# A change to a kernel

A Trainium2 kernel in raw Bass. Each change is traced through the code before it is run; then its result is given, and at the end why.

## The inputs

From the reference program:

~~~python
kernel_name = 'mk_xattn_ffn_d1_seqx_r2_27e98e'
~~~

The reference program's inputs, by name, type and shape:

~~~text
x: float32 [1, 4096, 512]
ctx_1024: float32 [1, 3202, 512]
L0_xattn_Wq: float32 [512, 512]
L0_xattn_bq: float32 [512]
L0_xattn_Wk: float32 [512, 512]
L0_xattn_bk: float32 [512]
L0_xattn_Wv: float32 [512, 512]
L0_xattn_bv: float32 [512]
L0_xattn_Wo: float32 [512, 512]
L0_xattn_bo: float32 [512]
L0_ffn_W_experts: float32 [8, 512, 512]
L0_ffn_b_experts: float32 [8, 512]
L0_ffn_W_router: float32 [8, 512]
L0_ffn_b_router: float32 [8]
~~~

## The kernel

This version passes the check below. Parts that the changes do not touch are left out, as marked.

~~~python
from contextlib import ExitStack
import concourse.bass as bass
from concourse import mybir
F32 = mybir.dt.float32
F32R = mybir.dt.float32r
U32 = mybir.dt.uint32
ROW = 516
RSTD_AT, SHIFT_AT, MIX_AT = 512, 513, 514
I32 = mybir.dt.int32
ALU = mybir.AluOpType
ACT = mybir.ActivationFunctionType
AX = mybir.AxisListType
ds = bass.ds
P = 128
CH = 512
EPS = 1e-5
HEADS, DH = 16, 32
HG = P // DH
WIDEST = 30.0
SLACK = 1.02
S_RING = 3
# ... lines 22 to 24 left out
REST_PAIR = 36
REST_AT = 22
REST_KEYS_AT = 9
# ... lines 28 to 34 stand in the diff
    S = ctxT.shape[1]
    KT = D // P
    NG = HEADS // HG
    NC = L // CH
    NSC = -(-S // CH)
    NT = -(-S // P)
    SP_ = NT * P
    LAST = S - (NT - 1) * P
    NE = br.shape[0]
    SCALE = float(DH) ** -0.5
    TPC = CH // P
    def dram(name, shape, dt):
        return nc.dram_tensor(name, shape, dt, kind="Internal").ap()
    kh_d = dram("kh_scratch", [P, NG, SP_], F32)
    kl_d = dram("kl_scratch", [P, NG, SP_], F32)
    v_d = dram("v_scratch", [P, NT, D], F32)
    qh_d = dram("qh_scratch", [P, NG, L], F32)
    ql_d = dram("ql_scratch", [P, NG, L], F32)
    shift_d = dram("shift_scratch", [HG, NG, L], F32)
    o_d = dram("o_scratch", [HEADS, P, KT, 2 * P], F32)
    table = dram("token_rows", [L, 2 * ROW], F32)
    ctx = ExitStack()
    with ctx:
        def sb(name, shape, dt, where=None):
            return (where or ctx).enter_context(nc.sbuf_tensor(name, shape, dt))
        def sem(name):
            return ctx.enter_context(nc.semaphore(name))
        psum = ctx.enter_context(nc.psum_tensor("psum", [P, 8, CH], F32))
        ident = sb("ident", [P, P], F32)
        ident_ready = sem("ident_ready")
        unbounded = sb("unbounded", [1, 1], I32)
        until_slots = ExitStack()
        q_st = [until_slots.enter_context(nc.sbuf_tensor("q_st0", [P, HG, CH], F32R, side="right"))]
        q_in = [sem(f"q_in{b}") for b in range(2)]
# ... lines 69 to 71 left out
        wr = sb("wr", [P, KT, NE], F32)
        bo_pair = sb("bo_pair", [P, D + P], F32R)
        br_all = sb("br_all", [P, NE], F32)
        small_in = sem("small_in")
        wo_in = sem("wo_in")
# ... lines 77 to 81 left out
        last = last_results(sb, sem, dram, shared_rows, o_d, o_stored)
        q_st.append(until_slots.enter_context(nc.sbuf_tensor("q_st1", [P, HG, CH], F32R, side="right")))
# ... lines 84 to 87 left out
        table_filled = sem("table_filled")
        attention(nc, ExitStack(), sb, sem, psum, unbounded, locals())
# ... lines 90 to 96 stand in the diff
            return sb0(name, shape, dt, mem)
        w_raw = [sb(f"w_raw_{n}", [P, KT, D], F32) for n in "kvq"]
# ... lines 99 to 116 left out
        squares = sb("squares", [P, NG, CH], F32R)
        of_head = sb("of_head", [P, NG, P], F32R)
        k_norms = sb("k_norms", [P, NSC], F32)
        q_norms = sb("q_norms", [P, NC], F32)
        k_norm = sb("k_norm", [P, 1], F32)
# ... lines 122 to 132 stand in the diff
        w_lo_ready = sem("w_lo_ready")
        wq_lo_ready = sem("wq_lo_ready")
# ... lines 135 to 156 left out
        x_lo = sem("x_lo")
        q_mm = sem("q_mm")
# ... lines 159 to 165 stand in the diff
        k_summed = sem("k_summed")
        q_summed = sem("q_summed")
        k_searched = sem("k_searched")
# ... lines 169 to 179 stand in the diff
        places = TPC // per_place
        pairs = (NSC - 1) // 2
        assert NSC % 2 == 1 and NC % 2 == 0 and HG * NG * NC == P
        K_SUM_BANK, Q_SUM_BANK = 0, 3
        LN_STEPS = TPC + 5
        half = NG // 2
# ... lines 186 to 192 left out
        def ahead(c, n):
            return not isinstance(c, int) or c + n < NC
        with nc.Block() as block:
            @block.sync
            def _(sp):
# ... lines 198 to 254 left out
                next_x(NC - 1, 1)
                for c in range(NC - 4, NC):
# ... lines 257 to 266 stand in the diff
                    sp.wait_ge(q_stored[b], 32 * (NC // 2))
            @block.gpsimd
# ... lines 269 to 295 left out
            def _(act):
# ... lines 297 to 345 left out
                def q_chunk(c, b, i):
# ... lines 347 to 349 left out
                    q_split(c, b, i, range(half, NG - 1))
                    if ahead(c, 2):
# ... lines 352 to 361 stand in the diff
                    dve.wait_ge(w_hi_ready, n + 1)
# ... lines 363 to 383 left out
                for k in range(KT):
                    last = k == KT - 1
                    for wanted, now, ready in ((2 * k + 1, w_hi_ready, w_lo_ready), (2 * k + 2, c_hi, c_lo)):
                        dve.wait_ge(now if last else first_hi, 1 if last else wanted)
# ... lines 388 to 394 stand in the diff
                        dve.memset(of_head[h * DH:(h + 1) * DH, j, HG * j + h:HG * j + h + 1].bitcast(F32), 1.0).then_inc(selector, 1)
# ... lines 396 to 410 left out
                    def step(ins, wait=True):
                        n[0] += 1
                        ins.then_inc(ln_step, 1)
                        if wait:
                            dve.wait_ge(ln_step, base + n[0])
# ... lines 416 to 464 left out
                dve.wait_ge(q_searched, NC)
                dve.tensor_reduce(k_norm[:], k_norms[:], AX.X, ALU.max).then_inc(fold, 1)
                dve.tensor_reduce(q_norm[:], q_norms[:], AX.X, ALU.max).then_inc(fold, 1)
# ... lines 468 to 482 stand in the diff
                    terms = [(k, a, b) for k in range(KT) for a, b in ((0, 0), (0, 1), (1, 0))]
                    for q, (k, a, b) in enumerate(terms):
                        mm = pe.matmul(psum[0:m, bank, 0:n], lhs[a](k), rhs[b](k), start=q == 0, stop=q == len(terms) - 1)
                    return mm
                def sum_squares(c, bank, w, squared, summed):
                    pe.wait_ge(squared, (c + 1) * NG)
                    for j in range(NG):
                        mm = pe.matmul(psum[:, bank, 0:w], of_head[:, j, :], squares[:, j, 0:w], start=j == 0, stop=j == NG - 1)
# ... lines 491 to 507 left out
                for k in range(KT):
# ... lines 509 to 515 left out
                    for j in range(NG):
                        terms = ((w_hi, a_hi), (w_hi, a_lo), (w_lo, a_hi))
                        for n, (W, A) in enumerate(terms):
                            mm = pe.matmul(psum[:, j, :], W[0][:, k, j * P:(j + 1) * P], A[0][:, k, :],
                                           start=k == 0 and n == 0, stop=last and n == len(terms) - 1)
                        if last:
# ... lines 522 to 528 stand in the diff
                    v_products(i * 2 + 1, 1, CH)
                    k_products(i * 2 + 2, 0, w_next)
                with pe.Fori(0, pairs - 1) as i:
# ... lines 532 to 558 left out
                def q_chunk(c, b, i):
# ... lines 560 to 564 left out
                    q_products(c, b, range(half, NG))
                q_chunks(pe, q_chunk)
                pe.wait_ge(q_searched, NC - 1)
# ... lines 568 to 575 stand in the diff
    spread_inv = sb("spread_inv", [P, CH // DH], F32)
# ... lines 577 to 583 left out
    o_left = sem("o_left")
# ... lines 585 to 596 stand in the diff
    part = q_st[i % 2][:, 2:4].rearrange("p h n -> p (h n)").rearrange("p (a k r) -> p a k r", a=2, r=P)
    return part[:, 0], part[:, 1]
def load_attended(eng, g, head):
    eng.dma_start(attended(g["q_st"], head).bitcast(F32), g["o_d"][head].rearrange("p k (u r) -> p k u r", u=2)).then_inc(g["o_in"][head % 2], 16)
# ... lines 601 to 608 left out
    dve.tensor_tensor(lo, attended(g["q_st"], i // 2)[:, :, i % 2, :].bitcast(F32), hi.bitcast(F32), ALU.subtract).then_inc(g["attended_low"], 1)
def project_rows(pe, psum, g, i, bank):
    hi, lo = attended_parts(g["q_st"], i)
    NG, wo_hi, wo_lo = g["NG"], g["wo_hi"], g["wo_lo"]
    pe.wait_ge(g["attended_low"], i + 1)
    terms = [(j, A, W) for j in range(NG) for A, W in ((hi, wo_hi), (hi, wo_lo), (lo, wo_hi))]
    bo, picks = g["bo_pair"][:, 0:g["D"]], g["bo_pair"][:, g["D"]:]
    pe.matmul(psum[:, bank, :], picks, bo, start=True, stop=False)
    for t, (j, A, W) in enumerate(terms):
        mm = pe.matmul(psum[:, bank, :], A[:, j, :], W[:, j, :], start=False, stop=t == len(terms) - 1)
    mm.then_inc(g["wo_mm"], 1)
def store_result(eng, a, j, c):
    place = a["o_d"].rearrange("n (a d) k r -> n d a k r", d=DH)
    b, k = c % 2, c // 2
    for h in range(HG):
        eng.dma_start(place[ds(j * HG + h, 1), :, 2 * b:2 * b + 2, ds(k, 1), :].rearrange("o d a x r -> (o d) a (x r)"),
                      a["o_sb"][c % 2][h * DH:(h + 1) * DH, :].rearrange("p (a r) -> p a r", a=2)).then_inc(a["o_stored"], 16)
# ... lines 626 to 644 left out
def attention(nc, mem, sb0, sem, psum, unbounded, g):
    S, SP_, NG, NC, NT, LAST, SCALE, D = (g[n] for n in "S SP_ NG NC NT LAST SCALE D".split())
    kh_d, kl_d, v_d, qh_d, ql_d, shift_d = (g[n] for n in "kh_d kl_d v_d qh_d ql_d shift_d".split())
    NIT = NG * NC
    NT = NT - 1
# ... lines 650 to 659 stand in the diff
    STORES = HG * 16
# ... lines 661 to 672 stand in the diff
        rest_mask = sb("rest_mask", [REST_ROWS, P], F32)
        rest_probs = sb("rest_probs", [REST_ROWS, CH], F32)
        rest_split = sb("rest_split", [REST_ROWS, CH], F32R)
# ... lines 676 to 678 left out
        wo_raw = even_sums[1]
# ... lines 680 to 682 left out
        neg = sb("neg", [P, HG, TPC], F32R)
        cuts = [0, *PIECE_ENDS, NT]
        pieces = [(a, b - a) for a, b in zip(cuts, cuts[1:])]
# ... lines 686 to 692 stand in the diff
        rest_used = sem("rest_used")
        ma_k_in = sem("ma_k_in")
        ma_q_in = sem("ma_q_in")
        ma_mm = sem("ma_mm")
        ma_max = sem("ma_max")
# ... lines 698 to 700 left out
        q_in = g["q_in"]
        k_in = [sem(f"k_in{b}") for b in range(2)]
        v_in = [sem(f"v_in{b}") for b in range(2)]
        odd_summed = sem("odd_summed")
        s_ready = sem("s_ready")
        exp_done = sem("exp_done")
        pv_done = sem("pv_done")
        added = sem("added")
        sums_ready, sums_copied, o_final, o_left = (results[n] for n in "sums_ready sums_copied o_final o_left".split())
        small_in, wo_in, wo_hi_ready, wo_lo_ready, o_stored = (
            g[n] for n in "small_in wo_in wo_hi_ready wo_lo_ready o_stored".split())
# ... lines 712 to 720 stand in the diff
            return n + (n >= REST_PAIR)
        def pair(n):
            return divmod(n - (n > REST_PAIR), 2)
        adds = NT - 2
# ... lines 725 to 729 left out
        def arrivals(j, n):
# ... lines 731 to 749 stand in the diff
                def divide(it):
                    spread_sums(pool, results, it)
                    broadcast_inverses(pool, results, it)
                for it in range(NIT - 1):
                    divide(it)
                    if it == 1:
                        pool.wait_ge(bo_high_ready, 1)
# ... lines 757 to 762 stand in the diff
                        load_k(sp, j, 0, S, ma_k_in)
                        with sp.Fori(0, NC) as c:
                            sp.wait_ge(ma_mm, j * (NC * TPC * HG * 2) + c * (TPC * HG * 2))
                            load_queries(sp, g, 0, j * NC + c, ma_q_in)
                            sp.wait_ge(ma_neg, j * NC + c + 1)
                            for h in range(HG):
# ... lines 769 to 833 stand in the diff
                sp.wait_ge(g["table_filled"], 32)
# ... lines 835 to 847 left out
                def step(it):
                    first = isinstance(it, int) and it == 0
                    for n in range(NP):
                        if n == FETCH_AT and not first:
                            fetch(it - 1)
                        if n == SUMS_COPY_AT and not first:
                            copy_sums(it - 1)
                        if n == FIRST_HIGH_AT and it == NIT - 1:
                            split_attended_high(act, g, 0)
                        t, half = pair(n)
                        slot = n % S_RING
                        if first and n == NP // 3:
                            act.wait_ge(wo_in, 16 * (3 * HG + 1))
                            act.activation(wo_hi, wo_raw[:], ACT.Copy).then_inc(wo_hi_ready, 1)
                            act.wait_ge(rest_v_stage, 3)
                            act.activation(rest_v[:], rest_raw[:], ACT.Copy).then_inc(rest_v_stage, 1)
                        if it == 1 and n == NP // 3:
                            act.wait_ge(small_in, 48)
                            act.activation(bo_pair[:, 0:D], bo_raw[:], ACT.Copy).then_inc(bo_high_ready, 1)
                        if n == REST_PAIR + 2:
                            act.wait_ge(exp_done, it * NP + (REST_PAIR + 1))
                            if not first:
                                act.wait_ge(rest_used, it)
                            act.activation(rest_split[:], rest_probs[:], ACT.Copy).then_inc(rest_high, 1)
                        act.wait_ge(s_ready, it * NP + (n + 1))
                        if n == REST_PAIR:
                            if not first:
                                act.wait_ge(rest_ready, it)
                            nc.scalar.activation(rest_probs[:], psum[0:REST_ROWS, 2 * slot, :], ACT.Exp, scale=SCALE).then_inc(exp_done, 1)
                            continue
                        if half == 0:
                            if it * NT + t >= P_RING:
                                was, u = divmod(it * NT + t - P_RING, NT)
                                act.wait_ge(pv_done, was * NT + u + 1)
                                act.wait_ge(added, was * adds + add_of(u) + 1)
                        nc.scalar.activation(probs[:, p_slot(it, t), 2 * half:2 * half + 2, :],
                                             psum[:, 2 * slot:2 * slot + 2, :], ACT.Exp, scale=SCALE).then_inc(exp_done, 1)
# ... lines 885 to 889 left out
            def _(dve):
                dve.memset(rest_raw[:], 0.0).then_inc(filled, 1)
# ... lines 892 to 898 stand in the diff
                                      ident[o:o + REST, o:o + REST:2].unsqueeze(2).to_broadcast([REST, HG, DH]),
                                      ident[o:o + REST, o + 1:o + REST:2].unsqueeze(2).to_broadcast([REST, HG, DH]), ALU.add).then_inc(rest_v_stage, 1)
                dve.wait_ge(rest_v_stage, 2)
                dve.tensor_copy(rest_ones[:], rest_mask[:]).then_inc(rest_v_stage, 1)
                with dve.If(dve.value_load(unbounded[0:1, 0:1], min_val=0, max_val=1) == 1):
                    with dve.Fori(0, NIT) as it:
                        k = 0
                        for t in range(TPC):
                            for h in range(HG):
                                for half in range(2):
# ... lines 909 to 911 left out
                                    dve.tensor_reduce(mx[:, t, h, half:half + 1],
                                                      psum[:, 4 * half:8, :].rearrange("p b n -> p (b n)")[:, 0:w], AX.X, ALU.max).then_inc(ma_max, 1)
                        dve.wait_ge(ma_max, (it + 1) * (TPC * HG * 2))
                        dve.tensor_tensor(mxx[:], mx[:, :, :, 0].rearrange("p t h -> p h t"), mx[:, :, :, 1].rearrange("p t h -> p h t"),
                                          ALU.max).then_inc(ma_fold, 1)
# ... lines 917 to 925 stand in the diff
                    dve.wait_ge(exp_done, it * NP + place(t, 1) + 1)
# ... lines 927 to 930 left out
                    if k > 1:
                        dve.wait_ge(added, it * adds + k - 1)
                    a = probs[:, p_slot(it, k)] if k < 2 else into[:]
                    nc.vector.tensor_tensor(into[:], a, probs[:, p_slot(it, t)], ALU.add).then_inc(added, 1)
                def step(it):
# ... lines 936 to 947 stand in the diff
                                              rest_split[DH:DH + REST, :].bitcast(F32), ALU.subtract).then_inc(rest_ready, 1)
                        if k == REST_LOW_AT and it == 0:
                            dve.wait_ge(rest_v_stage, 4)
                            dve.tensor_tensor(rest_v[2 * DH:], rest_raw[2 * DH:], rest_v[2 * DH:].bitcast(F32), ALU.subtract).then_inc(rest_v_stage, 1)
                        add(it, k)
                        if it > 0:
                            if k == INVERT_AT:
                                invert_sums(dve, results, it - 1)
                            if k == NORMALISE_AT:
                                normalise(dve, results, it - 1)
                        if k == FIRST_LOW_AT and it == NIT - 1:
                            split_attended_low(dve, g, 0)
# ... lines 960 to 962 left out
                    step(it)
# ... lines 964 to 1018 stand in the diff
                        pe.wait_ge(rest_v_stage, 5)
                    nc.tensor.matmul(psum[:, O_BANK, :], rest_v[:, it // NC, :], rest_split[:], start=False, stop=False)
                    pe.wait_ge(sums_copied, it)
                    nc.tensor.matmul(psum[:, SUM_BANK, :], rest_ones[:], rest_split[:], start=True, stop=False).then_inc(rest_used, 1)
                def over_keys(bank, lhs, rhs, start, stop):
                    for h in range(HG):
                        mm = nc.tensor.matmul(psum[h * DH:(h + 1) * DH, bank, :], lhs(h), rhs(h), start=start, stop=stop)
# ... lines 1026 to 1036 left out
                def sum_odd(it):
                    pe.wait_ge(added, it * adds + last_odd_add + 1)
                    over_keys(SUM_BANK, lambda h: ones[:], lambda h: odd_sums[:, h, :], False, False).then_inc(odd_summed, 1)
# ... lines 1040 to 1055 stand in the diff
                        if t == ODD_SUMS_AT and it > 0:
# ... lines 1057 to 1064 stand in the diff
                sum_odd(NIT - 1)
                sum_even(NIT - 1)
def routed_experts(nc, sb, sem, psum, ident, g):
    L, D, KT, NE = (g[n] for n in "L D KT NE".split())
    NTL = L // P
    K = 2
    NS = (L + NE * (P - 1)) // P
    table = g["table"]
# ... lines 1073 to 1075 left out
    before = sb("picked_before", [P, NTL + 1, K, NE], F32R)
# ... lines 1077 to 1090 left out
def route_tokens(nc, mem, sb0, sem, psum, ident, g, h):
    D, KT, NG, NE = (g[n] for n in "D KT NG NE".split())
    x, WeT, wr, br_all = (g[n] for n in "x WeT wr br_all".split())
    small_in, results, psum_sums = g["small_in"], g["last"], psum[:, 7, :]
    LAST = (HEADS // HG) * (g["L"] // CH) - 1
    STORES = HG * 16
    NTL, K, table, we_hi, we_lo, picked, before, mix = (h[n] for n in "NTL K table we_hi we_lo picked before mix".split())
# ... lines 1098 to 1102 left out
    ROUTE, SHARE, SCALE, CHOOSE, COUNT, EXPS, WEIGHTS = 6, 7, 5, 8, 10, 10, 11
    STEPS = (NGR - 1) * G4 + WEIGHTS + 1
    WO_BANKS, T_BANK, PART_BANK, R_BANK = 4, 4, 6, 7
# ... lines 1106 to 1109 left out
        def sb(name, shape, dt):
            return sb0(name, shape, dt, mem)
        we_raw = [sb(f"we_raw{b}", [P, D], F32) for b in range(RING)]
        xb = [sb(f"xb{b}", [P, D], F32) for b in range(RING)]
        rows = [sb(f"rows{b}", [P, G4, ROW], F32) for b in range(2)]
# ... lines 1115 to 1119 left out
        fold = sb("fold", [P, NE], F32)
# ... lines 1121 to 1261 left out
                def step(ins):
                    n[0] += 1
                    ins.then_inc(chain, 1)
                    dve.wait_ge(chain, n[0])
# ... lines 1266 to 1417 left out
def mix_experts(nc, mem, sb0, sem, psum, ident, g, h):
    D, KT, NE, L, out = (g[n] for n in "D KT NE L out".split())
    NTL, K, NS, table, we_hi, we_lo, picked, before, mix = (h[n] for n in "NTL K NS table we_hi we_lo picked before mix".split())
# ... lines 1421 to 1428 left out
    RANK_BANK, COUNT_BANK, PLACE_BANK, T_BANK = 0, 1, 2, 4
# ... lines 1430 to 1435 left out
        def sb(name, shape, dt):
            return sb0(name, shape, dt, mem)
# ... lines 1438 to 1460 left out
        place = xs[0].rearrange("p (i k e) -> p i k e", k=K, e=NE)
# ... lines 1462 to 1574 left out
                def step(ins):
                    c[0] += 1
                    ins.then_inc(chain, 1)
                    dve.wait_ge(chain, c[0])
# ... lines 1579 to 1746 left out
~~~

## The check

Each version is built for the chip and then run in the instruction-level simulator with its race detector on. The run must end, and the outputs must be finite and agree with the reference within bounds. A version can fail by a data race, a semaphore race, a deadlock, NaN or inf, wrong values, a read of memory that it has not written, or a refusal by the build. The simulator fills memory that was never written with NaN and refuses most reads of bytes that still belong to an earlier tile.

## Change 1, to the kernel above

~~~diff
--- before.py
+++ after.py
@@ -28,7 +28,9 @@
 REST_LOW_AT = 17
 SUMS_COPY_AT, INVERT_AT, NORMALISE_AT = 16, 9, 13
 FIRST_HIGH_AT, FIRST_LOW_AT = 40, 21
-LEAD = 7
+AHEAD_TILES = 2
+SHIFT_PART = 2
+TERMS = ((0, 0), (0, 1), (1, 0))
 PIECE_ENDS = (1, 4, 7, 10, 13, 16, 19, 22)
 def build_program(nc, x, ctxT, Wq, bq, Wk, bk, Wv, bv, Wo, bo, WeT, be, WrT, br, out):
     L, D = x.shape
@@ -90,7 +92,7 @@
         routed_experts(nc, sb, sem, psum, ident, locals())
 def projections(nc, mem, sb0, sem, psum, ident, ident_ready, unbounded, g):
     L, D, S, KT, NG, NC, NSC, NT, LAST, TPC = (g[n] for n in "L D S KT NG NC NSC NT LAST TPC".split())
-    x, ctxT, kh_d, kl_d, v_d, qh_d, ql_d, shift_d, SCALE = (g[n] for n in "x ctxT kh_d kl_d v_d qh_d ql_d shift_d SCALE".split())
+    x, ctxT, kh_d, kl_d, v_d, qh_d, ql_d, SCALE = (g[n] for n in "x ctxT kh_d kl_d v_d qh_d ql_d SCALE".split())
     last_w = S - (NSC - 1) * CH
     with mem:
         def sb(name, shape, dt):
@@ -122,11 +124,7 @@
         q_norm = sb("q_norm", [P, 1], F32)
         norms = sb("norms", [P, 1], F32)
         widest = sb("widest", [1, 1], F32)
-        bound = sb("bound", [1, 1], F32)
         too_wide = sb("too_wide", [1, 1], F32)
-        ones_row = sb("ones_row", [1, P], F32)
-        neg_bound = sb("neg_bound", [1, CH], F32)
-        neg_rows = squares[:, 0, :]
         w_in = {n: sem(f"w_in_{'kvq'[n]}") for n in (1, 2)}
         bias_in = sem("bias_in")
         w_hi_ready = sem("w_hi_ready")
@@ -159,7 +157,6 @@
         q_hi = sem("q_hi")
         q_lo = sem("q_lo")
         q_stored = [sem(f"q_stored{b}") for b in range(2)]
-        shift_stored = sem("shift_stored")
         selector = sem("selector")
         k_squared = sem("k_squared")
         q_squared = sem("q_squared")
@@ -169,11 +166,6 @@
         q_searched = sem("q_searched")
         fold = sem("fold")
         norms_turned = sem("norms_turned")
-        widest_ready = sem("widest_ready")
-        bound_ready = sem("bound_ready")
-        neg_ready = sem("neg_bound_ready")
-        neg_spread = sem("neg_bound_spread")
-        neg_rows_ready = sem("neg_rows_ready")
         ctx_v = ctxT.rearrange("(k p) s -> p k s", p=P)
         x_v = x.rearrange("(u p s) d -> p s u d", p=P, s=HEADS)
         per_place = L // HEADS // P
@@ -257,10 +249,6 @@
                     store_q(c, c % 2)
                 sp.wait_ge(q_stored[0], 32)
                 load_queries(sp, g, 0, 0, g["q_in"][0])
-                sp.wait_ge(neg_rows_ready, 1)
-                sp.dma_start(shift_d.rearrange("g j (c n) -> (g j c) n", n=CH), neg_rows.bitcast(F32)).then_inc(shift_stored, 16)
-                sp.wait_ge(shift_stored, 16)
-                load_shift(sp, g, 0, 0, g["q_in"][0])
                 for b in range(2):
                     sp.wait_ge(k_stored[b], 32 * ((NSC + 1 - b) // 2))
                     sp.wait_ge(v_stored[b], 16 * ((NSC + 1 - b) // 2 + (1 - b)))
@@ -352,10 +340,6 @@
                         x_stats(c + 2)
                     q_split(c, b, i, range(NG - 1, NG))
                 q_chunks(act, q_chunk)
-                act.wait_ge(widest_ready, 1)
-                act.activation(bound[:], widest[:], ACT.Sqrt, scale=SLACK).then_inc(bound_ready, 1)
-                act.wait_ge(neg_spread, 1)
-                act.activation(neg_rows, psum[:, Q_SUM_BANK, :], ACT.Copy).then_inc(neg_rows_ready, 1)
             @block.vector
             def _(dve):
                 def w_low(n):
@@ -388,7 +372,6 @@
                         raw_k, hi_k, lo_k = (w_raw[0], w_hi[0], w_lo[0]) if ready is w_lo_ready else (raw[0], a_hi[0], a_lo[0])
                         dve.tensor_tensor(lo_k[:, k, :], raw_k[:, k, :], hi_k[:, k, :].bitcast(F32), ALU.subtract).then_inc(ready if last else first_lo, 1)
                 dve.memset(of_head[:].bitcast(F32), 0.0).then_inc(selector, 1)
-                dve.memset(ones_row[:], 1.0).then_inc(selector, 1)
                 dve.wait_ge(selector, 1)
                 for j in range(NG):
                     for h in range(HG):
@@ -468,15 +451,14 @@
                 dve.wait_ge(fold, 2)
                 dve.tensor_tensor(norms[:], k_norm[:], q_norm[:], ALU.mult).then_inc(fold, 1)
                 dve.wait_ge(norms_turned, 1)
-                dve.tensor_reduce(widest[:], psum[0:1, K_SUM_BANK, 0:P], AX.X, ALU.max).then_inc(widest_ready, 1)
-                dve.wait_ge(bound_ready, 1)
-                dve.tensor_scalar(neg_bound[:], ones_row[:, 0:1].to_broadcast([1, CH]), bound[:], -1.0, ALU.mult, ALU.mult).then_inc(neg_ready, 1)
-                dve.tensor_scalar(too_wide[:], bound[:], WIDEST / SCALE, None, ALU.is_le).then_inc(fold, 1)
+                dve.tensor_reduce(widest[:], psum[0:1, K_SUM_BANK, 0:P], AX.X, ALU.max).then_inc(fold, 1)
                 dve.wait_ge(fold, 4)
+                dve.tensor_scalar(too_wide[:], widest[:], (WIDEST / SCALE) ** 2 / SLACK, None, ALU.is_le).then_inc(fold, 1)
+                dve.wait_ge(fold, 5)
                 dve.tensor_scalar(too_wide[:], too_wide[:], -1.0, 1.0, ALU.mult, ALU.add).then_inc(fold, 1)
-                dve.wait_ge(fold, 5)
+                dve.wait_ge(fold, 6)
                 dve.tensor_copy(unbounded[:], too_wide[:]).then_inc(fold, 1)
-                dve.wait_ge(fold, 6)
+                dve.wait_ge(fold, 7)
             @block.tensor
             def _(pe):
                 def products(bank, m, n, lhs, rhs):
@@ -522,7 +504,7 @@
                             mm.then_inc(k_mm, 1)
                 pe.wait_ge(w_hi_ready, 2)
                 pe.wait_ge(w_lo_ready, 2)
-                pe.wait_ge(selector, 2 + HEADS)
+                pe.wait_ge(selector, 1 + HEADS)
                 def ctx_pair(i, w_next):
                     v_products(i * 2, 0, CH)
                     k_products(i * 2 + 1, 1, CH)
@@ -568,8 +550,6 @@
                 sum_squares(NC - 1, Q_SUM_BANK, CH, q_squared, q_summed)
                 pe.wait_ge(fold, 3)
                 pe.transpose(psum[0:1, K_SUM_BANK, 0:P], norms[:], ident[:]).then_inc(norms_turned, 1)
-                pe.wait_ge(neg_ready, 1)
-                pe.matmul(psum[:, Q_SUM_BANK, :], ones_row[:], neg_bound[:], start=True, stop=True).then_inc(neg_spread, 1)
 def last_results(sb, sem, dram, shared_rows, o_d, o_stored):
     recip, o_sb = shared_rows[:, 0, :], [shared_rows[:, 1 + b, :] for b in range(2)]
     spread = sb("spread", [P, CH // DH], F32)
@@ -585,12 +565,11 @@
     o_final = sem("o_final")
     return locals()
 def load_queries(sp, g, b, it, count):
-    for r, src in enumerate((g["qh_d"], g["ql_d"], g["qh_d"])):
-        sp.dma_start(g["q_st"][b][r * DH:(r + 1) * DH, :, :].bitcast(F32),
-                     src.rearrange("(h d) j l -> d h (j l)", d=DH)[:, :, ds(it * CH, CH)]).then_inc(count, 16)
+    for part, src in enumerate((g["qh_d"], g["ql_d"])):
+        sp.dma_start(g["q_st"][b][:, part, :].bitcast(F32), src.rearrange("p j l -> p (j l)")[:, ds(it * CH, CH)]).then_inc(count, 16)
 def load_shift(sp, g, b, it, count):
-    sp.dma_start(g["q_st"][b][3 * DH:3 * DH + 1, :, :].bitcast(F32),
-                 g["shift_d"].rearrange("(o h) j l -> o h (j l)", o=1)[:, :, ds(it * CH, CH)]).then_inc(count, 16)
+    sp.dma_start(g["q_st"][b][0:P:DH, SHIFT_PART, :].bitcast(F32),
+                 g["shift_d"].rearrange("h j l -> h (j l)")[:, ds(it * CH, CH)]).then_inc(count, 16)
 def attended(q_st, head):
     return q_st[head % 2][:, 0:2].rearrange("p h n -> p (h n)").rearrange("p (k u r) -> p k u r", u=2, r=P)
 def attended_parts(q_st, i):
@@ -650,10 +629,8 @@
     REST = HG * LAST
     REST_ROWS = 2 * DH + REST
     NP = 2 * NT + 1
-    ROWS = 3 * DH
-    FILLS = 4
+    FILLS = 8 + HG
     ident = g["ident"]
-    SH = ROWS
     O_BANK, SUM_BANK = 6, 7
     results = g["last"]
     TPC = CH // P
@@ -661,12 +638,14 @@
     with mem:
         def sb(name, shape, dt):
             return sb0(name, shape, dt, mem)
-        k_st = sb("k_st", [SH + 1, HG, S], F32R)
-        q_st = [q[0:SH + 1] for q in g["q_st"]]
+        k_st = sb("k_st", [P, 2, S], F32R)
+        q_st = g["q_st"]
+        shift_ones = sb("shift_ones", [P, P], F32R)
         v_st = sb("v_st", [P, NT, P], F32)
         ones = sb("ones", [P, DH], F32)
         bo_raw = sb("bo_raw", [P, D], F32)
-        rest_k = sb("rest_k", [SH + 1, HG * (REST_ROWS + LAST)], F32R)
+        rest_k = sb("rest_k", [P, 2, 3 * DH], F32R)
+        rest_shift = sb("rest_shift", [P, 3 * DH], F32R)
         rest_v = sb("rest_v", [REST_ROWS, NG, P], F32R)
         rest_raw = sb("rest_raw", [REST_ROWS, NG, P], F32)
         rest_ones = sb("rest_ones", [REST_ROWS, P], F32R)
@@ -686,7 +665,7 @@
         K_PIECES = len(pieces)
         piece_of = {a: n for n, (a, _) in enumerate(pieces)}
         filled = sem("filled")
-        rows_filled = sem("rows_filled")
+        picks_filled = sem("picks_filled")
         rest_v_stage = sem("rest_v_stage")
         rest_high = sem("rest_high")
         rest_ready = sem("rest_ready")
@@ -712,9 +691,8 @@
         wo_hi, wo_lo, wr, bo_pair, br_all = (g[n] for n in "wo_hi wo_lo wr bo_pair br_all".split())
         bo_high_ready = g["bo_high_ready"]
         def load_k(sp, j, first, n, count):
-            for r, src in enumerate((kh_d, kh_d, kl_d)):
-                sp.dma_start(k_st[r * DH:(r + 1) * DH, :, first:first + n].bitcast(F32),
-                             src[:, ds(j, 1), first:first + n].rearrange("(h d) o s -> d (h o) s", d=DH)).then_inc(count, 16)
+            for part, src in enumerate((kh_d, kl_d)):
+                sp.dma_start(k_st[:, part:part + 1, first:first + n].bitcast(F32), src[:, ds(j, 1), first:first + n]).then_inc(count, 16)
         assert NP % S_RING == 0 and LAST == 2
         def place(t, half):
             n = 2 * t + half
@@ -731,19 +709,17 @@
             return j * -(-(K_PIECES - n % 2) // 2) + n // 2 + 1
         def piece_end(n):
             return S if n == K_PIECES - 1 else sum(pieces[n]) * P
-        def fill_rows(eng, heads, count):
-            for n, (a, m) in enumerate(pieces):
-                eng.memset(k_st[SH:SH + 1, heads[0]:heads[1], a * P:piece_end(n)].bitcast(F32), 1.0).then_inc(count, 1)
+        def queries_in(it, shifted):
+            per = 48 if shifted else 32
+            return per * (it // 2 + 1) - (16 if shifted and it % 2 == 0 else 0)
         with nc.Block() as block:
             @block.gpsimd
             def _(pool):
-                fill_rows(pool, (0, HG // 2), rows_filled)
-                pool.wait_ge(rows_filled, K_PIECES)
-                pool.memset(bo_pair[:, D:].bitcast(F32), 0.0).then_inc(rows_filled, 1)
-                pool.wait_ge(rows_filled, K_PIECES + 1)
+                pool.memset(bo_pair[:, D:].bitcast(F32), 0.0).then_inc(picks_filled, 1)
+                pool.wait_ge(picks_filled, 1)
                 for r in (0, DH):
-                    pool.memset(bo_pair[r:r + 1, D:].bitcast(F32), 1.0).then_inc(rows_filled, 1)
-                pool.wait_ge(rows_filled, K_PIECES + 3)
+                    pool.memset(bo_pair[r:r + 1, D:].bitcast(F32), 1.0).then_inc(picks_filled, 1)
+                pool.wait_ge(picks_filled, 3)
                 pool.wait_ge(wo_hi_ready, 1)
                 pool.tensor_tensor(wo_lo, wo_raw[:], wo_hi.bitcast(F32), ALU.subtract).then_inc(wo_lo_ready, 1)
                 pool.wait_ge(wo_lo_ready, 1)
@@ -757,6 +733,65 @@
                         pool.tensor_tensor(bo_pair[DH:2 * DH, 0:D], bo_raw[DH:2 * DH, :], bo_pair[DH:2 * DH, 0:D].bitcast(F32), ALU.subtract).then_inc(wo_lo_ready, 1)
             @block.sync
             def _(sp):
+                def queries(it, b, shifted):
+                    load_queries(sp, g, b, it, q_in[b])
+                    if shifted:
+                        load_shift(sp, g, b, it, q_in[b])
+                def keys(j, before, n):
+                    a, m = pieces[n]
+                    if before is not None:
+                        sp.wait_ge(s_ready, before * NP + place(a + m - 1, 1) + 1)
+                    sp.wait_ge(k_in[n % 2], 32 * (arrivals(j, n) - 1))
+                    load_k(sp, j, a * P, piece_end(n) - a * P, k_in[n % 2])
+                def values(j, before, n):
+                    a, m = pieces[n]
+                    if before is not None:
+                        sp.wait_ge(pv_done, before * NT + (a + m))
+                    sp.wait_ge(v_in[n % 2], 16 * (arrivals(j, n) - 1))
+                    sp.dma_start(v_st[:, a:a + m, :], v_d[:, a:a + m, ds(j * P, P)]).then_inc(v_in[n % 2], 16)
+                def result(it):
+                    j, c = divmod(it, NC)
+                    sp.wait_ge(o_final, it + 1)
+                    store_result(sp, results, j, c)
+                def step(it, shifted):
+                    j, c = divmod(it, NC)
+                    reload = c == NC - 1 and j + 1 < NG
+                    if reload:
+                        for n in range(K_PIECES - 1):
+                            keys(j + 1, it, n)
+                            values(j + 1, it, n)
+                    if it > 0:
+                        result(it - 1)
+                    if reload:
+                        keys(j + 1, it, K_PIECES - 1)
+                    if it + 2 < NIT:
+                        sp.wait_ge(s_ready, (it + 1) * NP)
+                        queries(it + 2, it % 2, shifted)
+                    if reload:
+                        values(j + 1, it, K_PIECES - 1)
+                def weighted(shifted):
+                    keys(0, None, 0)
+                    for n in range(K_PIECES):
+                        if n > 0:
+                            keys(0, None, n)
+                        values(0, None, n)
+                    sp.wait_ge(filled, FILLS)
+                    queries(1, 1, shifted)
+                    for o in (0, DH, 2 * DH):
+                        for h in range(HG):
+                            sp.dma_start(rest_raw[o + h * LAST:o + (h + 1) * LAST, :, h * DH:(h + 1) * DH],
+                                         v_d[0:LAST, NT, :].rearrange("p (j x) -> p j x", j=NG)[:, :, h * DH:(h + 1) * DH]).then_inc(wo_in, 16)
+                    sp.dma_start(wo_raw[:], g["Wo"].rearrange("(j p) n -> p j n", p=P)).then_inc(wo_in, 16)
+                    sp.dma_start(wr[:], g["WrT"].rearrange("(k p) e -> p k e", p=P)).then_inc(small_in, 16)
+                    sp.dma_start(bo_raw[:], g["bo"].rearrange("(o n) -> o n", o=1).to_broadcast(list(bo_raw.shape))).then_inc(small_in, 16)
+                    sp.dma_start(br_all[:], g["br"].rearrange("(o n) -> o n", o=1).to_broadcast(list(br_all.shape))).then_inc(small_in, 16)
+                    sp.dma_start(g["table"][:, ROW:ROW + D], g["x"]).then_inc(g["table_filled"], 16)
+                    sp.dma_start(g["table"][:, ROW + D:2 * ROW], g["x"][:, 0:ROW - D]).then_inc(g["table_filled"], 16)
+                    for it in range(NIT - 1):
+                        step(it, shifted)
+                    sp.wait_ge(s_ready, (NIT - 1) * NP)
+                    load_attended(sp, g, 0)
+                    step(NIT - 1, shifted)
                 with sp.If(sp.value_load(unbounded[0:1, 0:1], min_val=0, max_val=1) == 1):
                     with sp.Fori(0, NG) as j:
                         sp.wait_ge(ma_mm, j * (NC * TPC * HG * 2))
@@ -769,65 +804,12 @@
                                 sp.dma_start(shift_d[h, ds(j, 1), ds(c * CH, CH)].rearrange("o (t p) -> p (o t)", p=P),
                                              neg[:, h, :].bitcast(F32), allow_slow_non_contiguous=True).then_inc(ma_stored, 16)
                     sp.wait_ge(ma_stored, NIT * HG * 16)
+                    sp.wait_ge(filled, FILLS)
                     load_queries(sp, g, 0, 0, ma_q_in)
                     load_shift(sp, g, 0, 0, ma_q_in)
-                def queries(it, b):
-                    load_queries(sp, g, b, it, q_in[b])
-                    load_shift(sp, g, b, it, q_in[b])
-                def keys(j, before, n):
-                    a, m = pieces[n]
-                    if before is not None:
-                        sp.wait_ge(s_ready, before * NP + place(a + m - 1, 1) + 1)
-                    sp.wait_ge(k_in[n % 2], 48 * (arrivals(j, n) - 1))
-                    load_k(sp, j, a * P, piece_end(n) - a * P, k_in[n % 2])
-                def values(j, before, n):
-                    a, m = pieces[n]
-                    if before is not None:
-                        sp.wait_ge(pv_done, before * NT + (a + m))
-                    sp.wait_ge(v_in[n % 2], 16 * (arrivals(j, n) - 1))
-                    sp.dma_start(v_st[:, a:a + m, :], v_d[:, a:a + m, ds(j * P, P)]).then_inc(v_in[n % 2], 16)
-                def result(it):
-                    j, c = divmod(it, NC)
-                    sp.wait_ge(o_final, it + 1)
-                    store_result(sp, results, j, c)
-                def step(it):
-                    j, c = divmod(it, NC)
-                    reload = c == NC - 1 and j + 1 < NG
-                    if reload:
-                        for n in range(K_PIECES - 1):
-                            keys(j + 1, it, n)
-                            values(j + 1, it, n)
-                    if it > 0:
-                        result(it - 1)
-                    if reload:
-                        keys(j + 1, it, K_PIECES - 1)
-                    if it + 2 < NIT:
-                        sp.wait_ge(s_ready, (it + 1) * NP)
-                        queries(it + 2, it % 2)
-                    if reload:
-                        values(j + 1, it, K_PIECES - 1)
-                keys(0, None, 0)
-                for n in range(K_PIECES):
-                    if n > 0:
-                        keys(0, None, n)
-                    values(0, None, n)
-                queries(1, 1)
-                sp.wait_ge(filled, FILLS)
-                for o in (0, DH, 2 * DH):
-                    for h in range(HG):
-                        sp.dma_start(rest_raw[o + h * LAST:o + (h + 1) * LAST, :, h * DH:(h + 1) * DH],
-                                     v_d[0:LAST, NT, :].rearrange("p (j x) -> p j x", j=NG)[:, :, h * DH:(h + 1) * DH]).then_inc(wo_in, 16)
-                sp.dma_start(wo_raw[:], g["Wo"].rearrange("(j p) n -> p j n", p=P)).then_inc(wo_in, 16)
-                sp.dma_start(wr[:], g["WrT"].rearrange("(k p) e -> p k e", p=P)).then_inc(small_in, 16)
-                sp.dma_start(bo_raw[:], g["bo"].rearrange("(o n) -> o n", o=1).to_broadcast(list(bo_raw.shape))).then_inc(small_in, 16)
-                sp.dma_start(br_all[:], g["br"].rearrange("(o n) -> o n", o=1).to_broadcast(list(br_all.shape))).then_inc(small_in, 16)
-                sp.dma_start(g["table"][:, ROW:ROW + D], g["x"]).then_inc(g["table_filled"], 16)
-                sp.dma_start(g["table"][:, ROW + D:2 * ROW], g["x"][:, 0:ROW - D]).then_inc(g["table_filled"], 16)
-                for it in range(NIT - 1):
-                    step(it)
-                sp.wait_ge(s_ready, (NIT - 1) * NP)
-                load_attended(sp, g, 0)
-                step(NIT - 1)
+                    weighted(True)
+                with sp.Else():
+                    weighted(False)
                 sp.wait_ge(s_ready, NIT * NP)
                 load_attended(sp, g, 1)
                 sp.wait_ge(o_stored, (NIT - 1) * STORES)
@@ -892,7 +874,13 @@
                 dve.memset(rest_k[:].bitcast(F32), 0.0).then_inc(filled, 1)
                 dve.memset(rest_mask[:], 0.0).then_inc(filled, 1)
                 dve.memset(ones[:], 1.0).then_inc(filled, 1)
-                fill_rows(dve, (HG // 2, HG), filled)
+                dve.memset(shift_ones[:].bitcast(F32), 1.0).then_inc(filled, 1)
+                for b in range(2):
+                    dve.memset(q_st[b][:, SHIFT_PART, :].bitcast(F32), 0.0).then_inc(filled, 1)
+                dve.memset(rest_shift[:].bitcast(F32), 0.0).then_inc(filled, 1)
+                dve.wait_ge(filled, 8)
+                for h in range(HG):
+                    dve.memset(rest_shift[h * DH:h * DH + 1, :].rearrange("p (o x) -> p o x", x=DH)[:, :, h * LAST:(h + 1) * LAST].bitcast(F32), 1.0).then_inc(filled, 1)
                 dve.wait_ge(filled, FILLS)
                 for o in (0, DH):
                     dve.tensor_tensor(rest_mask[o:o + REST, :].rearrange("p (h d) -> p h d", d=DH),
@@ -917,9 +905,8 @@
                         dve.wait_ge(ma_fold, it + 1)
                         dve.wait_ge(ma_stored, it * (HG * 16))
                         dve.tensor_scalar(neg[:], mxx[:], -1.0, None, ALU.mult).then_inc(ma_neg, 1)
-                def rest_places(o):
-                    n = REST_ROWS + LAST
-                    return rest_k.rearrange("p (h x) -> p h x", x=n)[:, :, o:o + LAST]
+                def rest_places(h):
+                    return rest_k[h * DH:(h + 1) * DH].rearrange("p a (o x) -> p a o x", x=DH)[:, :, :, h * LAST:(h + 1) * LAST]
                 def add(it, k):
                     t = k + 2
                     into = odd_sums if t % 2 else even_sums[it % 2]
@@ -936,12 +923,9 @@
                     for k in range(adds):
                         if k == REST_KEYS_AT and it % NC == 0:
                             dve.wait_ge(filled, FILLS)
-                            dve.wait_ge(k_in[(K_PIECES - 1) % 2], 48 * arrivals(it // NC, K_PIECES - 1))
-                            if it == 0:
-                                dve.wait_ge(rows_filled, K_PIECES)
-                                dve.wait_ge(filled, FILLS + K_PIECES)
-                            for o in (0, DH, 2 * DH):
-                                dve.tensor_copy(rest_places(o), k_st[:, :, S - LAST:S])
+                            dve.wait_ge(k_in[(K_PIECES - 1) % 2], 32 * arrivals(it // NC, K_PIECES - 1))
+                            for h in range(HG):
+                                dve.tensor_copy(rest_places(h), k_st[h * DH:(h + 1) * DH, :, S - LAST:S].unsqueeze(2).to_broadcast([DH, 2, 3, LAST]))
                         if k == REST_LOW_AT:
                             dve.wait_ge(rest_high, it + 1)
                             dve.tensor_tensor(rest_split[DH:DH + REST, :], rest_probs[DH:DH + REST, :],
@@ -964,55 +948,43 @@
                 split_attended_low(dve, g, 1)
             @block.tensor
             def _(pe):
-                with pe.If(pe.value_load(unbounded[0:1, 0:1], min_val=0, max_val=1) == 1):
-                    with pe.Fori(0, NG) as j:
-                        with pe.Fori(0, NC) as c:
-                            it = j * NC + c
-                            pe.wait_ge(ma_k_in, (j + 1) * 48)
-                            pe.wait_ge(ma_q_in, (it + 1) * 48)
-                            k = 0
-                            for t in range(TPC):
-                                for h in range(HG):
-                                    for half in range(2):
-                                        if k >= 2:
-                                            pe.wait_ge(ma_max, it * (TPC * HG * 2) + (k - 1))
-                                        elif k == 0:
-                                            pe.wait_ge(ma_max, it * (TPC * HG * 2))
-                                        k += 1
-                                        for b in range(4 * half, min(4 * half + 4, -(-S // CH))):
-                                            w = min(CH, S - b * CH)
-                                            mm = pe.matmul(psum[:, b, 0:w], q_st[0][0:ROWS, h, t * P:(t + 1) * P],
-                                                           k_st[0:ROWS, h, b * CH:b * CH + w], start=True, stop=True)
-                                        mm.then_inc(ma_mm, 1)
-                    pe.wait_ge(ma_q_in, (NIT * 3 + 4) * 16)
-                def scores(it, n):
-                    b, (t, half) = it % 2, pair(n)
-                    if n == 0:
-                        pe.wait_ge(q_in[b], (it // 2 + 1) * 64)
-                    if t in piece_of and half == 0 and n != REST_PAIR:
-                        pe.wait_ge(k_in[piece_of[t] % 2], 48 * arrivals(it // NC, piece_of[t]))
-                        if it == 0:
-                            pe.wait_ge(rows_filled, piece_of[t] + 1)
-                            pe.wait_ge(filled, FILLS + piece_of[t] + 1)
-                    slot = n % S_RING
-                    if it * NP + n >= S_RING:
-                        pe.wait_ge(exp_done, it * NP + n + 1 - S_RING)
-                    if n == REST_PAIR:
-                        if it % NC == 0:
-                            pe.wait_ge(added, it * adds + REST_KEYS_AT + 1)
+                def products(bank, h, b, t, term, start, stop):
+                    part, of = TERMS[term]
+                    rows = slice(h * DH, (h + 1) * DH)
+                    return nc.tensor.matmul(psum[:, bank, :], k_st[rows, part, t * P:(t + 1) * P], q_st[b][rows, of, :], start=start, stop=stop)
+                def scores(it, t, shifted):
+                    b, n = it % 2, place(t, 0)
+                    if t == 0:
+                        pe.wait_ge(q_in[b], queries_in(it, shifted))
+                    if t in piece_of:
+                        pe.wait_ge(k_in[piece_of[t] % 2], 32 * arrivals(it // NC, piece_of[t]))
+                    if it * NP + n + 1 >= S_RING:
+                        pe.wait_ge(exp_done, it * NP + n + 2 - S_RING)
+                    for term in range(len(TERMS)):
+                        last = term == len(TERMS) - 1 and not shifted
                         for h in range(HG):
-                            mm = nc.tensor.matmul(psum[0:REST_ROWS, 2 * slot, :], rest_k[:, h * REST_ROWS:(h + 1) * REST_ROWS],
-                                                  q_st[b][:, h, :], start=h == 0, stop=h == HG - 1)
-                        mm.then_inc(s_ready, 1)
-                        return
-                    for h in (2 * half, 2 * half + 1):
-                        mm = nc.tensor.matmul(psum[:, 2 * slot + h % 2, :], k_st[:, h, t * P:(t + 1) * P],
-                                              q_st[b][:, h, :], start=True, stop=True)
+                            bank = 2 * ((n + h // 2) % S_RING) + h % 2
+                            mm = products(bank, h, b, t, term, term == 0, last)
+                            if last and h % 2:
+                                mm.then_inc(s_ready, 1)
+                    if shifted:
+                        for h in range(HG):
+                            bank = 2 * ((n + h // 2) % S_RING) + h % 2
+                            row = slice(h * DH, h * DH + 1)
+                            mm = nc.tensor.matmul(psum[:, bank, :], shift_ones[row, :], q_st[b][row, SHIFT_PART, :], start=False, stop=True)
+                            if h % 2:
+                                mm.then_inc(s_ready, 1)
+                def rest_scores(it, shifted):
+                    b, bank = it % 2, 2 * (REST_PAIR % S_RING)
+                    pe.wait_ge(exp_done, it * NP + REST_PAIR + 1 - S_RING)
+                    if it % NC == 0:
+                        pe.wait_ge(added, it * adds + REST_KEYS_AT + 1)
+                    for term, (part, of) in enumerate(TERMS):
+                        mm = nc.tensor.matmul(psum[0:REST_ROWS, bank, :], rest_k[:, part, 0:REST_ROWS], q_st[b][:, of, :],
+                                              start=term == 0, stop=term == len(TERMS) - 1 and not shifted)
+                    if shifted:
+                        mm = nc.tensor.matmul(psum[0:REST_ROWS, bank, :], rest_shift[:, 0:REST_ROWS], q_st[b][:, SHIFT_PART, :], start=False, stop=True)
                     mm.then_inc(s_ready, 1)
-                def burst_end(t):
-                    e = 2 * t + LEAD
-                    e += e >= REST_PAIR
-                    return e + (S_RING - 1 - e) % S_RING
                 def weigh_rest(it):
                     pe.wait_ge(rest_ready, it + 1)
                     if it == 0:
@@ -1040,16 +1012,21 @@
                 def sum_even(it):
                     pe.wait_ge(added, (it + 1) * adds)
                     over_keys(SUM_BANK, lambda h: ones[:], lambda h: even_sums[it % 2][:, h, :], False, True).then_inc(sums_ready, 1)
-                pe.wait_ge(filled, FILLS)
-                def step(it):
-                    n = 0 if it == 0 else burst_end(NT - 1) + 1 - NP
+                def ahead(it, t, shifted):
+                    if t == NT:
+                        it, t = it + 1, 0
+                    elif t > NT:
+                        it, t = it + 1, t - NT
+                    if it < NIT:
+                        if 2 * t == REST_PAIR:
+                            rest_scores(it, shifted)
+                        scores(it, t, shifted)
+                def step(it, shifted):
                     for t in range(NT):
-                        while n <= burst_end(t):
-                            if n < NP:
-                                scores(it, n)
-                            elif it + 1 < NIT:
-                                scores(it + 1, n - NP)
-                            n += 1
+                        if it == 0 and t == 0:
+                            for u in range(AHEAD_TILES):
+                                ahead(0, u, shifted)
+                        ahead(it, t + AHEAD_TILES, shifted)
                         if t == REST_AT:
                             weigh_rest(it)
                         weigh(it, t)
@@ -1057,8 +1034,35 @@
                             sum_odd(it - 1)
                         if t == EVEN_SUMS_AT and it > 0:
                             sum_even(it - 1)
-                for it in range(NIT):
-                    step(it)
+                pe.wait_ge(filled, FILLS)
+                with pe.If(pe.value_load(unbounded[0:1, 0:1], min_val=0, max_val=1) == 1):
+                    with pe.Fori(0, NG) as j:
+                        with pe.Fori(0, NC) as c:
+                            it = j * NC + c
+                            pe.wait_ge(ma_k_in, (j + 1) * 32)
+                            pe.wait_ge(ma_q_in, (it + 1) * 32)
+                            k = 0
+                            for t in range(TPC):
+                                for h in range(HG):
+                                    rows = slice(h * DH, (h + 1) * DH)
+                                    for half in range(2):
+                                        if k >= 2:
+                                            pe.wait_ge(ma_max, it * (TPC * HG * 2) + (k - 1))
+                                        elif k == 0:
+                                            pe.wait_ge(ma_max, it * (TPC * HG * 2))
+                                        k += 1
+                                        for b in range(4 * half, min(4 * half + 4, -(-S // CH))):
+                                            w = min(CH, S - b * CH)
+                                            for term, (part, of) in enumerate(TERMS):
+                                                mm = pe.matmul(psum[:, b, 0:w], q_st[0][rows, of, t * P:(t + 1) * P],
+                                                               k_st[rows, part, b * CH:b * CH + w], start=term == 0, stop=term == len(TERMS) - 1)
+                                        mm.then_inc(ma_mm, 1)
+                    pe.wait_ge(ma_q_in, (NIT * 2 + 3) * 16)
+                    for it in range(NIT):
+                        step(it, True)
+                with pe.Else():
+                    for it in range(NIT):
+                        step(it, False)
                 pe.wait_ge(wo_lo_ready, 2)
                 pe.wait_ge(exp_done, NIT * NP)
                 project_rows(pe, psum, g, 0, 0)
~~~

### Trace

1. Hunks in order.
- Constants: `LEAD` becomes `AHEAD_TILES = 2`, `SHIFT_PART`, `TERMS`.
- Projections: bound, `ones_row`, `neg_bound`, their semaphores, the `shift_d` store and the first shift load go; `fold` and `selector` are renumbered.
- `load_queries` and `load_shift`: `q_st` holds parts 0 and 1 (high, low) on 128 partitions, with the shift on rows 0, 32, 64, 96 of part 2.
- Attention buffers: `k_st` [P,2,S], `rest_k` [P,2,96], new `shift_ones` and `rest_shift`, `FILLS` 12, `picks_filled`.
- `load_k`: two DMAs, count 32. SP body is wrapped in `weighted(shifted)` under If/Else.
- DVE: new fills, new rest copies. PE: row-tiled products, new look-ahead, both branches.

2. Sizes. `HG * NG * NC == P` with NG = 4 gives NC = 8, NIT = 32. `LAST == 2`, NSC odd, `NP % 3 == 0` and tile ends beyond 22 give inner NT = 25, S = 3202, NP = 51, adds = 23 and 9 pieces. REST = 8, REST_ROWS = 72, within 96 columns.

3. Does `fold` still count? The two reduces give 2 and `norms` gives 3, where PE waits 3. `widest` gives 4, wait 4; the compare 5, wait 5; the flip 6, wait 6; the copy 7, wait 7. The sums are squared norms, so `widest <= (WIDEST/SCALE)**2/SLACK` is the earlier test up to the placement of the slack. `selector` is 1 + 16, and PE waits `1 + HEADS`. Closed.

4. Is dropping the bound safe for exp? In the Else branch scaled scores are at most about 30, so exp is at most about 1e13 and a sum of 3202 at most about 4e16. That is finite in fp32, and the normalisation cancels a common factor. Unused rest rows give exp(0) = 1, met by zeros in `rest_raw` and the mask.

5. Fills. `rest_raw`, `rest_k`, `rest_mask`, `ones`, `shift_ones`, two `q_st` parts and `rest_shift` make 8. `dve.wait_ge(filled, 8)` precedes four memsets onto `rest_shift`, giving 12. The `q_st` memsets touch part 2 only, while the query load left by the projections writes parts 0 and 1. The shift loads come behind `sp.wait_ge(filled, FILLS)` in both places. PE waits 12 before its If. Every new name is written before it is read.

6. Query counts. Unshifted: it=0 waits 32 (the projection load), it=1 waits 32 on `q_in[1]`, it=2 waits 64, it=31 waits 512 = 16 loads of 32. Shifted: it=0 waits 32, it=2 waits 80 = 32 + 48, it=1 waits 48. `ma_q_in` ends at 32·32 + 48, and (64+3)·16 = 1072 agrees. Reload follows `s_ready` at (it+1)·NP, after every matmul reading that buffer.

7. Key counts. Each piece adds 32. Piece 8 of j=0 has `arrivals` 5, so DVE waits 160, and SP waited 128 before issuing it. For j=1 these are 320 and 288. Reloading piece 8 waits `s_ready` at it·51 + place(24,1) + 1 = it·51 + 51, all scores of the tile row. Is `rest_k` overwritten early? At k=9 DVE has waited for exp of tile 10 in the new iteration, after the previous rest matmuls in PE order. PE then waits `added` at it·23 + 10. Closed.

8. Layout. `kh_d` partitions are (h d), so `k_st[h*32:(h+1)*32]` is head h. Terms (0,0), (0,1), (1,0) are kh·qh, kh·ql, kl·qh, the same three as the stacked rows. `rest_places(h)` is [32,2,3,2], and the input after unsqueeze and broadcast is also [32,2,3,2]. Columns 32o + 2h + {0,1} match the `rest_raw` rows. The other heads' rows hold zeros, so a 128-row contraction gives head h alone.

9. PSUM banks. Tile 0: n=0, heads 0 to 3 in banks 0,1,2,3. Tile 1: n=2, banks 4,5,0,1, waiting `exp_done` 1, which frees slot 0. Tile 2: n=4, banks 2,3,4,5, waiting 3. In general the wait is n−1, meaning exp of pair n−2, the last user of slot n+1. Rest: n=36, bank 0, wait 34. Tile 18: n=37, banks 2 to 5, wait 36. Do two row tiles write one bank together, the collision the Trainium skill's PSUM page describes? Within a tile each head owns its bank. Across tiles an exp wait lies between. The rest matmuls are alone in bank 0. The max pass keeps one head per bank until `ma_max`. Each bank has one accumulation group, started once and stopped at its last term or the shift.

10. `s_ready`: the last term (or shift) increments at h=1 and h=3, so pairs come in n order, and the rest increments between 35 and 37. The TensorE page says matmuls complete in program order, so head 0 is covered by head 1's increment.

11. Could the shorter look-ahead deadlock? Before `weigh(it, 0)` PE has issued pairs 0 to 5, needing exp of pair 2. The old burst went to pair 8. ACT's `fetch(it - 1)` at `FETCH_AT` must be reachable without that weigh, so `FETCH_AT` at most 6 is needed where 9 sufficed. Its value is left out, and nothing printed shows it above 6. For `SUMS_COPY_AT` 16, PE now needs exp pair 2E+2 where E is `EVEN_SUMS_AT`, less than before. Rest at t=16 needs `added` of tile 11, well behind. At t=22 `weigh_rest` needs ACT's pair 38 and DVE's k=17, both served by scores already issued. At t=23 and 24 the next iteration's tiles 0 and 1 need pieces 0 and 1, reloaded after early tiles. The last iteration stops by `it < NIT`.

12. Operands. Row slices start at 0, 32, 64, 96, the starts that the TensorE page gives. The K=1 shift operands start there too. Memsets and copies start at those partitions as well. The shift DMA steps partitions in dim 0 only, as the DMA page requires. `k_st` falls from 51232 to 25616 bytes per partition, far more than the additions. `Else` on an engine is new here; the printed lines show no fault in it.

13. Picks: `picks_filled` reaches 1, then 3, both awaited by pool; PE reaches `bo_pair` through `wo_lo_ready`. Attended parts reuse `q_st[0][:, 2:4]` at n=40 of it=31, after it=30 has finished with the shift.

14. Weighing: the riskiest new access is the row-tiled write into a ring of six banks, closed by `exp_done` at n + 2 − S_RING. Residual risk is the unseen `FETCH_AT` and the Else construct. The forecast is that it passes.

Verdict before the run: it passes the check (chance of passing: 77 in 100).

### Result

The version passed the check.

## Why change 1 passed

A near version failed with a data race:

~~~text
RaceCondition: Single-core race (core 0)
WRITE(rest_shift) without proper synchronization with prior op WRITE(rest_shift) which is DVE instruction #324, but this WRITE is only synchronized with DVE instructions through #323.
Prior Instruction I-8980 : DVE Memset out=[dt.float32@rest_shift_set:[[96, 128], [1, 96]]] mode=Const constant=0 
Current Instruction I-8982 : DVE Memset wait:S[filled]>=7 out=[dt.float32@rest_shift_set:[[96, 1], [32, 3], [1, 2]]] mode=Const constant=1065353216  update:S[filled]++1
~~~

From that version to this one:

~~~diff
--- before.py
+++ after.py
@@ -630,5 +630,5 @@
     REST_ROWS = 2 * DH + REST
     NP = 2 * NT + 1
-    FILLS = 7 + HG
+    FILLS = 8 + HG
     ident = g["ident"]
     O_BANK, SUM_BANK = 6, 7
@@ -878,6 +878,6 @@
                 for b in range(2):
                     dve.memset(q_st[b][:, SHIFT_PART, :].bitcast(F32), 0.0).then_inc(filled, 1)
-                dve.memset(rest_shift[:].bitcast(F32), 0.0)
-                dve.wait_ge(filled, 7)
+                dve.memset(rest_shift[:].bitcast(F32), 0.0).then_inc(filled, 1)
+                dve.wait_ge(filled, 8)
                 for h in range(HG):
                     dve.memset(rest_shift[h * DH:h * DH + 1, :].rearrange("p (o x) -> p o x", x=DH)[:, :, h * LAST:(h + 1) * LAST].bitcast(F32), 1.0).then_inc(filled, 1)
~~~

The easiest place to break was the set-up of `rest_shift` on the DVE: one memset writes zeros over [128, 96], then four memsets write 1.0 into rows 0, 32, 64 and 96 of the same buffer. Both sit on one engine, but the checker does not take program order as ordering two DVE writes: the message reports a race between two DVE memsets of `rest_shift` although one follows the other on that engine. The passing code has the zero memset end in `.then_inc(filled, 1)` and puts `dve.wait_ge(filled, 8)` before the loop. The increments are `rest_raw`, `rest_k`, `rest_mask`, `ones`, `shift_ones`, two for `q_st`, and `rest_shift`: eight. The four ones-memsets bring it to `FILLS = 8 + HG` = 12, which PE awaits before any product.

The near version lacked that increment and waited for 7. Seven earlier fills met the wait, so I-8982 was ordered only through #323, while the zero memset I-8980 was #324.

The PSUM ring also holds. In a tile the four heads, which are four row tiles, have four different banks. Tile 1 (n = 2) reuses banks 0 and 1 only after `exp_done` reaches 1; in general the wait `n + 2 - S_RING` covers pair n-2, the last user of the slot of pair n+1.

The trace in hindsight. The forecast was right. Step 5 decided it: it counted eight fills, noted that `dve.wait_ge(filled, 8)` stands before the four overlapping memsets, and reached 12. Step 9 closed the other large risk, the banks of the row tiles. Two doubts rested on something not printed or not known: in step 11 the value of `FETCH_AT`, and in step 12 the use of `Else`. The pass settles that the build accepts the construct and that the path taken did not deadlock in the simulator. Which branch the test inputs took is not printed, so the other branch counts as not run, as does the chip.

To carry over. When a change clears a new buffer and then writes part of it again on the same engine, count the increments up to the wait between them and check that the clearing write, or a later compute instruction of that engine, is one of those counted.
